# A change to a kernel

A Trainium2 kernel in Tile for eight cores. Each change is traced through the code before it is run; then its result is given, and at the end why.

## The inputs

From the reference program:

~~~python
kernel_name = 'mk_perceiver_d1_seqx_r8_d2a0ea'
~~~

The reference program's inputs, by name, type and shape, before any split over the cores:

~~~text
x: bfloat16 [128, 32, 128]
ctx_768: bfloat16 [128, 257, 96]
L0_xattn_Wq: bfloat16 [128, 1024]
L0_xattn_Wk: bfloat16 [96, 1024]
L0_xattn_Wv: bfloat16 [96, 1024]
L0_xattn_Wo: bfloat16 [1024, 128]
L0_xattn_bo: bfloat16 [128]
L0_attn_mix_k: bfloat16 [1, 1, 128]
L0_attn_mix_v: bfloat16 [1, 1, 128]
L0_attn_mix_r: bfloat16 [1, 1, 128]
L0_attn_W_key: bfloat16 [128, 128]
L0_attn_W_value: bfloat16 [128, 128]
L0_attn_W_receptance: bfloat16 [128, 128]
L0_attn_W_output: bfloat16 [128, 128]
L0_attn_time_decay: bfloat16 [16]
L0_attn_time_first: bfloat16 [16]
L0_ffn_Wr: bfloat16 [8, 128]
L0_ffn_br: bfloat16 [8]
L0_ffn_W1: bfloat16 [8, 512, 128]
L0_ffn_b1: bfloat16 [8, 512]
L0_ffn_W2: bfloat16 [8, 128, 512]
L0_ffn_b2: bfloat16 [8, 128]
~~~

## The kernel

This version passes the check below.

~~~python
from contextlib import nullcontext
from concourse import mybir
from concourse.masks import make_identity
dt = mybir.dt
F = mybir.ActivationFunctionType
A = mybir.AluOpType
AX = mybir.AxisListType
BF, FP = dt.bfloat16, dt.float32
G = 2
NB = 8
RAW = 2
SLOW = False
URG = 13
def input_shard_spec():
    ax = ("core_a", "core_b", "hbm")
    return {"x": (ax, None, None), "ctx_768": (ax, None, None)}
class K:
    pass
def load(nc, ins, cp):
    k = K()
    V, S, T, P, D = nc.vector, nc.scalar, nc.tensor, nc.gpsimd, nc.sync
    def c(shape, d, name):
        return cp.tile(shape, d, name=name)
    k.c = c
    k.x = c([128, G, 2, 128], BF, "x_in")
    k.wkT = c([128, 8, 96], BF, "wkT")
    k.wqT = c([128, 8, 128], BF, "wqT")
    k.wvT = c([128, 8, 96], BF, "wvT")
    k.ctxA = c([128, 16, 2, 128], BF, "ctxA")
    k.ctx = c([128, 16, 2, 96], BF, "ctx")
    k.cl = c([16, 96], BF, "cl")
    k.clw = c([1, RAW, 96], BF, "clw")
    k.clb = c([128, 16, 96], BF, "clb")
    k.wo = c([128, 8, 128], BF, "wo")
    k.bo_b = c([128, 128], BF, "bo_b")
    k.rwn = c([128, 4, 128], BF, "rwn")
    k.sm = c([48, 128], BF, "sm")
    k.td = c([1, 2, 16], BF, "td")
    k.wr = c([8, 129], BF, "wr")
    k.b2 = c([8, 128], BF, "b2")
    k.w1n = c([128, 32, 128], BF, "w1n")
    def ctx_load(eng, lo, hi):
        eng.dma_start(out=k.ctx[:, lo:hi].rearrange("p b j e -> p b (j e)"),
                      in_=ins["ctx_768"][lo:hi, 0:256, :].rearrange("b (p j) e -> p b (j e)", j=2))
    D.dma_start_transpose(k.wkT[:], ins["L0_xattn_Wk"][:, :])
    S.dma_start(out=k.x[:].rearrange("p a i c -> p a (i c)"),
                in_=ins["x"][:, :, :].flatten().rearrange("(a p ic) -> p a ic", a=G, p=128))
    S.dma_start(out=k.cl[:], in_=ins["ctx_768"][:, 256, :])
    D.dma_start_transpose(k.wqT[:], ins["L0_xattn_Wq"][:, :])
    for j in range(2):
        S.dma_start(out=k.ctxA[:, 0:RAW, j, 0:96],
                    in_=ins["ctx_768"][0:RAW, 0:256, :].rearrange("b (p j) e -> p b j e", j=2)[:, :, j])
    S.dma_start(out=k.clw[:], in_=ins["ctx_768"][0:RAW, 256, :].unsqueeze(0))
    D.dma_start(out=k.clb[:, RAW:], in_=ins["ctx_768"][RAW:, 256, :].partition_broadcast(128))
    ctx_load(D, RAW, 4)
    ctx_load(D, 4, 8)
    D.dma_start_transpose(k.wvT[:], ins["L0_xattn_Wv"][:, :])
    D.dma_start(out=k.wo[:], in_=ins["L0_xattn_Wo"][:, :].rearrange("(j p) c -> p j c", p=128))
    ctx_load(D, 8, 16)
    for n, w in enumerate(("W_key", "W_value", "W_receptance", "W_output")):
        D.dma_start(out=k.rwn[:, n, :], in_=ins["L0_attn_" + w][:, :])
    S.preload_act_table_set("natural_log_exp_and_others")
    return k
def load_small(nc, k, ins):
    P = nc.gpsimd
    for n, w in enumerate(("mix_k", "mix_v", "mix_r")):
        P.dma_start(out=k.sm[n:n + 1, :], in_=ins["L0_attn_" + w][0, :, :])
    P.dma_start(out=k.sm[3:35, :], in_=ins["L0_ffn_b1"][:, :].rearrange("e (c f) -> (e c) f", f=128))
    P.dma_start(out=k.td[:, 0, :], in_=ins["L0_attn_time_decay"][:].unsqueeze(0))
    P.dma_start(out=k.td[:, 1, :], in_=ins["L0_attn_time_first"][:].unsqueeze(0))
    P.dma_start(out=k.bo_b[:], in_=ins["L0_xattn_bo"][:].partition_broadcast(128))
def load_w1(nc, k, ins):
    P = nc.gpsimd
    for q in range(4):
        P.dma_start(out=k.w1n[:, 8 * q:8 * q + 8, :],
                    in_=ins["L0_ffn_W1"][2 * q:2 * q + 2, :, :].rearrange("e (c f) d -> f (e c) d", f=128))
    P.dma_start(out=k.wr[:, 0:128], in_=ins["L0_ffn_Wr"][:, :])
    P.dma_start(out=k.wr[:, 128:129], in_=ins["L0_ffn_br"][:].unsqueeze(1))
    P.dma_start(out=k.b2[:], in_=ins["L0_ffn_b2"][:, :])
def setup(nc, k, ps):
    c = k.c
    V, S, T, P, D = nc.vector, nc.scalar, nc.tensor, nc.gpsimd, nc.sync
    wz = c([128, 512], BF, "wz")
    V.memset(wz[:], 0.0)
    warm = ps.tile([128, 512], FP, name="warm", tag="psO", bufs=2)
    for _ in range(16):
        T.matmul(warm[:], lhsT=wz[:, 0:128], rhs=wz[:], start=True, stop=True)
    k.ident = c([128, 128], BF, "ident")
    make_identity(nc, k.ident[:])
    k.identf = c([128, 128], FP, "identf")
    P.tensor_copy(k.identf[:], k.ident[:])
    k.eps = c([128, 1], FP, "eps")
    V.memset(k.eps[:], 1e-5)
    V.memset(k.ctxA[:, :, :, 97:128], 0.0)
    V.memset(k.ctxA[:, :, :, 96:97], 1.0)
    k.ones = c([128, 128], BF, "ones")
    V.memset(k.ones[:], 0.0)
    V.memset(k.ones[0:1, :], 1.0)
    k.ln20 = c([128, 1], FP, "ln20")
    V.memset(k.ln20[:], -13.862943611198906)
    k.onec = c([128, 1], BF, "onec")
    V.memset(k.onec[:], 1.0)
    k.clr = c([128, RAW, 97], BF, "clr")
    V.memset(k.clr[:], 0.0)
    V.memset(k.clr[0:1, :, 96:97], 1.0)
    k.ctxT = c([128, 16, 2, 128], BF, "ctxT")
    k.M = c([128, 16, 128], BF, "M")
    V.memset(k.M[:, :, 96:128], 0.0)
    k.clT = c([128, 16], FP, "clT")
    k.clZ = c([128, 16], BF, "clZ")
    V.memset(k.clT[:], 0.0)
    V.memset(k.clZ[:], 0.0)
    k.os = [c([128, 2, 4, 128], BF, f"os{n}") for n in range(3)]
    for t in k.os:
        V.memset(t[:, :, :, 96:128], 0.0)
    k.VO = c([128, 16, 128], BF, "VO")
    V.memset(k.VO[96:128], 0.0)
    k.VOs = c([128, 128], BF, "VOs")
    V.memset(k.VOs[96:128, :], 0.0)
    k.q = [c([128, 16, 2, 128], BF, f"q{g}") for g in range(G)]
    k.OT = [c([128, NB, 512], BF, f"OT{g}") for g in range(G)]
    k.hs = [c([128, 4, 256], BF, f"hs{n}") for n in range(3)]
    k.xbo = c([128, G, 2, 128], FP, "xbo")
    k.rwT = c([128, 4, 128], BF, "rwT")
    k.woT = k.rwT[:, 3, :]
    k.w1m = c([128, 32, 128], BF, "w1m")
    k.w1T = c([128, 32, 128], BF, "w1T")
    k.w2T = c([128, 4, 1024], BF, "w2T")
    k.xn3 = [c([128, 2, 128], FP, f"xn3_{g}") for g in range(G)]
    k.x2T = [c([128, NB, 33], BF, f"x2T{g}") for g in range(G)]
    k.ekp = [c([128, NB, 33], FP, f"ekp{g}") for g in range(G)]
    k.ebp = [c([128, NB, 33], FP, f"ebp{g}") for g in range(G)]
    for g in range(G):
        for t in (k.x2T[g], k.ekp[g], k.ebp[g]):
            V.memset(t[:, :, 0:1], 0.0)
        V.memset(k.xn3[g][:, :, 0:1], 1.0)
def cl_prep(nc, k, ps):
    pc = ps.tile([96, 16], BF, name="pc", tag="mm", bufs=2)
    nc.tensor.transpose(pc[:], k.cl[:], k.ident[0:16, 0:16])
    nc.vector.tensor_copy(k.clT[0:96, :], pc[:])
    nc.vector.tensor_copy(k.clZ[0:96, RAW:], pc[:, RAW:])
def ctx_raw(nc, k, ps, lo, hi):
    for lo in range(lo, hi, 2):
        pt = ps.tile([128, 2, 2, 128], BF, name="pct", tag="mm", bufs=2)
        for b in range(2):
            for j in range(2):
                nc.tensor.transpose(pt[:, b, j, :], k.ctxA[:, lo + b, j, :], k.ident[:])
        for b in range(2):
            nc.vector.tensor_scalar(k.ctxT[:, lo + b], pt[:, b], k.clT[:, lo + b:lo + b + 1], None, A.subtract)
def ctx_sub(nc, k, lo, hi):
    nc.gpsimd.tensor_tensor(k.ctxA[:, lo:hi, :, 0:96], k.ctx[:, lo:hi],
                            k.clb[:, lo:hi].unsqueeze(2).to_broadcast([128, hi - lo, 2, 96]), A.subtract)
def ctx_tr(nc, k, lo, hi):
    nc.sync.dma_start_transpose(k.ctxT[:, lo:hi].rearrange("e b j p -> e (b j) p"),
                                k.ctxA[:, lo:hi].rearrange("p b j e -> p (b j e)"))
def fold_q(nc, k, ps):
    for t in range(2):
        pm = ps.tile([128, 2, 512], FP, name="pm", tag="S", bufs=2)
        for a in range(2):
            for q in range(4):
                h = 2 * (4 * a + q) + t
                nc.tensor.matmul(pm[:, a, 96 * q:96 * q + 96], lhsT=k.wqT[64 * t:64 * t + 64, h // 2, :],
                                 rhs=k.wkT[64 * t:64 * t + 64, h // 2, :], start=True, stop=True)
        dst = k.M[:, :, 0:96].rearrange("p (a q t) e -> p t a q e", a=2, t=2)[:, t]
        src = pm[:, :, 0:384].rearrange("p a (q e) -> p a q e", e=96)
        for a in range(2):
            if t:
                nc.scalar.activation(dst[:, a], src[:, a], F.Copy, scale=0.125)
            else:
                nc.vector.tensor_scalar(dst[:, a], src[:, a], 0.125, None, A.mult)
def fold_v(nc, k, ps):
    for j in range(4):
        pm = ps.tile([96, 4, 128], FP, name="pvo", tag="mm", bufs=2)
        for q in range(4):
            h = 2 * (4 * (j // 2) + q) + j % 2
            r0 = 64 * (h % 2)
            nc.tensor.matmul(pm[:, q, :], lhsT=k.wvT[r0:r0 + 64, h // 2, :], rhs=k.wo[r0:r0 + 64, h // 2, :],
                             start=True, stop=True)
        dst = k.VO[0:96].rearrange("p (a q t) e -> p a t q e", a=2, t=2)[:, j // 2, j % 2]
        if j == 2:
            nc.vector.tensor_copy(dst, pm[:])
        else:
            nc.scalar.activation(dst, pm[:], F.Copy)
        yield
    pm = ps.tile([96, 128], FP, name="pvs", tag="mm", bufs=2)
    for j in range(8):
        nc.tensor.matmul(pm[:], lhsT=k.wvT[:, j, :], rhs=k.wo[:, j, :], start=(j == 0), stop=(j == 7))
    nc.vector.tensor_copy(k.VOs[0:96, :], pm[:])
    yield
def prep_rwkv(nc, k, ps):
    c = k.c
    V, S, T, P, D = nc.vector, nc.scalar, nc.tensor, nc.gpsimd, nc.sync
    tdr = c([1, 2, 16, 8], BF, "tdr")
    V.tensor_copy(tdr[:], k.td[:].unsqueeze(3).to_broadcast([1, 2, 16, 8]))
    one = c([1, 1], BF, "one")
    V.memset(one[:], 1.0)
    yield
    smT = ps.tile([128, 48], BF, name="smT", tag="mm", bufs=2)
    T.transpose(smT[:, 0:35], k.sm[0:35, :], k.ident[0:35, 0:35])
    ptd = ps.tile([128, 2], FP, name="ptd", tag="psO", bufs=2)
    for n in range(2):
        T.matmul(ptd[:, n:n + 1], lhsT=tdr[:, n, :, :].rearrange("o h e -> o (h e)"), rhs=one[:],
                 start=True, stop=True)
    yield
    k.cols = c([128, 35], FP, "cols")
    V.tensor_copy(k.cols[:], smT[:, 0:35])
    k.om = c([128, 3], FP, "om")
    V.tensor_scalar(k.om[:], k.cols[:, 0:3], -1.0, 1.0, A.mult, A.add)
    k.eu = c([128, 4], FP, "eu")
    S.activation(k.eu[:, 0:2], ptd[:], F.Exp)
    S.activation(k.eu[:, 2:3], k.eu[:, 0:1], F.Exp, scale=-1.0)
    yield
    yield
    k.wc = c([128, 3], FP, "wc")
    V.tensor_scalar(k.wc[:, 0:1], k.eu[:, 2:3], 1e-7, None, A.max)
    V.tensor_tensor(k.wc[:, 1:2], k.wc[:, 0:1], k.eu[:, 1:2], A.mult)
    V.tensor_scalar(k.wc[:, 2:3], k.wc[:, 0:1], 1e-6, None, A.mult)
    dec = c([128, 33], FP, "dec")
    V.tensor_scalar(dec[:], k.tio[:], k.eu[:, 0:1], 87.3, A.mult, A.is_le)
    V.tensor_scalar(dec[:], dec[:], k.wc[:, 0:1], None, A.mult)
    V.memset(dec[:, 0:1], 0.0)
    V.memset(dec[:, 32:33], 0.0)
    k.dec1 = dec
    yield
def pool_pre(nc, k):
    c, P = k.c, nc.gpsimd
    k.tio = c([128, 33], FP, "tio")
    P.iota(k.tio[:], [[1, 33]], base=0, channel_multiplier=0, allow_small_or_imprecise_dtypes=True)
    k.blk = c([128, 128], BF, "blk")
    P.memset(k.blk[:], 1.0)
    bv = k.blk[:].rearrange("p (h e) -> p h e", e=8)
    P.affine_select(out=bv, in_=bv, pattern=[[-8, 16], [0, 8]], compare_op=A.is_ge, fill=0.0, base=0,
                    channel_multiplier=1)
    P.affine_select(out=bv, in_=bv, pattern=[[8, 16], [0, 8]], compare_op=A.is_ge, fill=0.0, base=7,
                    channel_multiplier=-1)
    k.rank = c([128, 8], FP, "rk")
    P.iota(k.rank[:], [[-1, 8]], base=8, channel_multiplier=0, allow_small_or_imprecise_dtypes=True)
def pool_rwkv(nc, k):
    c, P = k.c, nc.gpsimd
    P.tensor_tensor(k.xbo[:].rearrange("p a i c -> p (a i) c"), k.x[:].rearrange("p a i c -> p (a i) c"),
                    k.bo_b[:].unsqueeze(1).to_broadcast([128, 2 * G, 128]), A.add)
    k.wA = c([128, 3, 128], BF, "wA")
    k.wB = c([128, 3, 128], BF, "wB")
    for w, m in ((k.wA, k.cols), (k.wB, k.om)):
        P.tensor_tensor(w[:], k.rwT[:, 0:3, :], m[:, 0:3].unsqueeze(2).to_broadcast([128, 3, 128]), A.mult)
    k.dec = c([128, NB, 33], FP, "dec8")
    P.tensor_copy(k.dec[:], k.dec1[:].unsqueeze(1).to_broadcast([128, NB, 33]))
def pool_w1(nc, k):
    c, P = k.c, nc.gpsimd
    k.wrm = c([8, 128], FP, "wrm")
    for q in range(4):
        sl = slice(8 * q, 8 * q + 8)
        P.tensor_tensor(k.w1m[:, sl, 1:128], k.w1n[:, sl, 1:128],
                        k.w1n[:, sl, 0:1].to_broadcast([128, 8, 127]), A.subtract)
        P.tensor_copy(k.w1m[:, sl, 0], k.cols[:, 3 + 8 * q:11 + 8 * q])
    P.tensor_tensor(k.wrm[:], k.wr[:, 0:128], k.wr[:, 0:1].to_broadcast([8, 128]), A.subtract)
    P.tensor_copy(k.wrm[:, 0:1], k.wr[:, 128:129])
def w1_tr(nc, k, q):
    sl = slice(8 * q, 8 * q + 8)
    nc.sync.dma_start_transpose(k.w1T[:, sl, :], k.w1m[:, sl, :].rearrange("f n d -> f (n d)"))
def w2_tr(nc, k, ins, q):
    nc.sync.dma_start_transpose(k.w2T[:, :, 256 * q:256 * q + 256],
                                ins["L0_ffn_W2"][2 * q:2 * q + 2, :, :].rearrange("e d f -> (e d) f"))
def prep_router(nc, k, ps):
    pw = ps.tile([128, 8], FP, name="pw", tag="mm", bufs=2)
    nc.tensor.transpose(pw[:], k.wrm[:], k.identf[0:8, 0:8])
    k.wrh = k.c([128, 8], BF, "wrh")
    k.wrl = k.c([128, 8], BF, "wrl")
    nc.vector.tensor_copy(k.wrh[:], pw[:])
    nc.vector.tensor_tensor(k.wrl[:], pw[:], k.wrh[:], A.subtract)
def behind(tc, later, earlier):
    tc.add_manual_dep(later.ins, earlier.ins.name, mybir.DependencyInfo(
        mybir.DependencyClass.NoSync, mybir.DependencyReason.DATA), reason="order")
def ln_stats(nc, k, wp, src):
    V, S = nc.vector, nc.scalar
    st = wp.tile([128, 2, 6], FP, name="st")
    mv = wp.tile([128, 2, 2], FP, name="mv")
    for i in range(2):
        V.bn_stats(st[:, i, :], src[:, i, :])
    for i in range(2):
        V.bn_aggr(mv[:, i, :], st[:, i, :])
    rs = wp.tile([128, 2, 2], FP, name="rs")
    S.activation(rs[:, :, 0], mv[:, :, 1], F.Ln, bias=k.eps[:])
    S.activation(rs[:, :, 1], rs[:, :, 0], F.Exp, scale=-0.5)
    return mv, rs
def ln_apply(nc, src, dst, mr, c0=0):
    mv, rs = mr
    for i in range(2):
        nc.vector.tensor_scalar(dst[:, i, c0:], src[:, i, c0:], mv[:, i, 0:1], rs[:, i, 1:2], A.subtract, A.mult)
def qproj(nc, k, g, wp, ps, first):
    V, S, T, P = nc.vector, nc.scalar, nc.tensor, nc.gpsimd
    mr = ln_stats(nc, k, wp, k.x[:, g])
    yield
    yield
    xn = wp.tile([128, 2, 128], BF, name="xn")
    ln_apply(nc, k.x[:, g], xn, mr)
    yield
    pt = ps.tile([128, 2, 128], BF, name="pt", tag="mm", bufs=2)
    for i in range(2):
        T.transpose(pt[:, i, :], xn[:, i, :], k.ident[:])
    yield
    xnT = wp.tile([128, 256], BF, name="xnT")
    V.tensor_copy(xnT[:], pt[:].rearrange("p i n -> p (i n)"))
    yield
    q = k.q[g]
    if first:
        plan = ((0, 4, "S", S), (4, 2, "mm", V), (6, 4, "S", S), (10, 2, "mm", V), (12, 2, "psO", V), (14, 2, "psO", S))
    else:
        plan = [(h, 2, "mm", (S, V)[h // 2 % 2]) for h in range(0, 16, 2)]
    for h, n, tag, eng in plan:
        pq = ps.tile([128, n, 256], FP, name="pq" + tag, tag=tag, bufs=2)
        for u in range(n):
            T.matmul(pq[:, u, :], lhsT=k.M[:, h + u, :], rhs=xnT[:], start=True, stop=True)
        yield
        dst = q[:, h:h + n].rearrange("e h i p -> e h (i p)")
        if eng is S:
            S.activation(dst, pq[:], F.Copy)
        else:
            V.tensor_copy(dst, pq[:])
        yield
class Attn:
    def __init__(self, nc, k, wp, ps, slow):
        self.nc, self.k, self.wp, self.ps, self.slow = nc, k, wp, ps, slow
        self.s, self.p, self.nm = {}, {}, {}
    def S(self, b):
        nc, k, wp, ps = self.nc, self.k, self.wp, self.ps
        V, S, T = nc.vector, nc.scalar, nc.tensor
        q = k.q[b // NB]
        bl = b % NB
        cs = slice(16 * bl, 16 * bl + 16)
        sT = self.s[b] = ps.tile([128, 2, 512], FP, name="sT", tag="S", bufs=2)
        if self.slow:
            nm = wp.tile([128, 4], FP, name="nm")
            nmb = self.nm[b] = wp.tile([128, 4], BF, name="nmb")
            qb = wp.tile([128, 16, 2, 16], BF, name="qb")
            V.tensor_copy(qb[:], q[:, :, :, cs])
            qf = qb[:].rearrange("e h i p -> e (h i p)")
            for t in range(4):
                sn = ps.tile([128, 256], FP, name="sn", tag="mm", bufs=2)
                T.matmul(sn[:], lhsT=qf[:, 128 * t:128 * t + 128],
                         rhs=k.ctxT[:, b].rearrange("e j p -> e (j p)"), start=True, stop=True)
                V.tensor_reduce(nm[:, t:t + 1], sn[:], AX.X, A.max)
            V.tensor_scalar(nmb[:], nm[:], 0.0, -1.0, A.max, A.mult)
        for j in range(2):
            T.matmul(sT[:, j, :], lhsT=k.ctxT[:, b, j, :], rhs=q[:, :, :, cs], start=True, stop=not self.slow)
            if self.slow:
                for t in range(4):
                    T.matmul(sT[:, j, 128 * t:128 * t + 128], lhsT=nmb[:, t:t + 1].to_broadcast([128, 128]),
                             rhs=k.ident[:], start=False, stop=(t == 3))
    def E(self, b):
        pT = self.p[b] = self.wp.tile([128, 2, 512], BF, name="pT")
        for j in range(2):
            self.nc.scalar.activation(pT[:, j, :], self.s[b][:, j, :], F.Exp)
    def O(self, b):
        nc, k, wp, ps = self.nc, self.k, self.wp, self.ps
        V, S, T = nc.vector, nc.scalar, nc.tensor
        raw, pT = b < RAW, self.p[b]
        o = self.o = ps.tile([128, 4, 97], FP, name="o", tag="psO", bufs=2)
        if self.slow:
            nmb = self.nm[b]
            el = ps.tile([1, 4, 128], FP, name="el", tag="mm", bufs=2)
            for t in range(4):
                T.matmul(el[:, t, :], lhsT=nmb[:, t:t + 1], rhs=k.ident[:], start=True, stop=True)
            er = wp.tile([1, 4, 128], BF, name="er")
            S.activation(er[:], el[:], F.Exp)
            self.last = wp.tile([128, 4], FP, name="last")
            S.activation(self.last[:], nmb[:], F.Exp)
        if raw:
            if self.slow:
                for t in range(4):
                    T.matmul(o[:, t, :], lhsT=er[:, t, :], rhs=k.clr[0:1, b, :], start=(t == 0), stop=False,
                             skip_group_check=True)
            else:
                T.matmul(o[:], lhsT=k.ones[:], rhs=k.clr[:, b, :].unsqueeze(1).to_broadcast([128, 4, 97]),
                         start=True, stop=False, skip_group_check=True)
        elif not self.slow:
            T.matmul(o[:, :, 96], lhsT=k.ones[:], rhs=k.ones[:, 0:4], start=True, stop=False, skip_group_check=True)
        for j in range(2):
            for t in range(4):
                T.matmul(o[:, t, :], lhsT=pT[:, j, 128 * t:128 * t + 128], rhs=k.ctxA[:, b, j, 0:97],
                         start=(self.slow and not raw and t == 0 and j == 0), stop=(j == 1), skip_group_check=True)
    def N1(self, b):
        k, o = self.k, self.o
        V = self.nc.vector
        r = k.r[:, b, :]
        if self.slow and b >= RAW:
            V.tensor_tensor(r, o[:, :, 96], self.last[:], A.add)
            V.reciprocal(r, r)
        else:
            V.reciprocal(r, o[:, :, 96])
    def N2(self, b):
        k, o = self.k, self.o
        self.nc.vector.tensor_tensor(k.os[(b // 2) % 3][:, b % 2, :, 0:96], o[:, :, 0:96],
                                     k.r[:, b, :].unsqueeze(2).to_broadcast([128, 4, 96]), A.mult)
    def late(self, b):
        return b % NB >= NB - (2, 4)[b // NB]
    def Xd(self, b):
        os, bl = self.k.os[(b // 2) % 3], b % NB
        self.nc.sync.dma_start_transpose(
            self.k.OT[b // NB][:, bl - 1:bl + 1, :].rearrange("e b (t n) -> e (b t) n", t=4),
            os[:].rearrange("n b t e -> n (b t e)"))
    def Xp(self, b):
        os, bl = self.k.os[(b // 2) % 3], b % NB
        pz = self.ps.tile([128, 4, 128], BF, name="pz", tag="psO", bufs=2)
        for t in range(4):
            self.nc.tensor.transpose(pz[:, t, :], os[:, bl % 2, t, :], self.k.ident[:])
        dst = self.k.OT[b // NB][:, bl, :]
        self.nc.scalar.activation(dst, pz[:].rearrange("e t n -> e (t n)"), F.Copy)
def rwkv(nc, k, g, wp, ps, at, x1s, x2s):
    V, S, T, P = nc.vector, nc.scalar, nc.tensor, nc.gpsimd
    if g == 0:
        yT = ps.tile([128, 2, 128], FP, name="yT", tag="mm", bufs=2)
    else:
        yT2 = ps.tile([128, 2, 512], FP, name="yT", tag="S", bufs=2)
        yT = yT2[:, 0, 0:256].rearrange("c (i n) -> c i n", i=2)
    OTv = k.OT[g][:].rearrange("e b (h i p) -> e h i b p", h=16, i=2)
    yv = (yT[:] if g == 0 else yT).rearrange("c i (b p) -> c i b p", b=NB)
    cl = k.clZ[:, g * NB:g * NB + NB].unsqueeze(1).unsqueeze(3).to_broadcast([128, 2, NB, 16])
    for lo, hi in ((0, 4), (4, 8)):
        T.matmul(yv[:, :, lo:hi], lhsT=k.VOs[:], rhs=cl[:, :, lo:hi], start=(lo == 0), stop=False,
                 skip_group_check=True)
        for h in range(16):
            T.matmul(yv[:, :, lo:hi], lhsT=k.VO[:, h, :], rhs=OTv[:, h, :, lo:hi], start=False, stop=(h == 15),
                     skip_group_check=True)
            if h == 7:
                yield
        if lo == 0:
            yield
    yield
    yS = wp.tile([128, 2, 128], FP, name="yS")
    S.activation(yS[:], yT[:] if g == 0 else yT, F.Copy)
    yield
    y = ps.tile([128, 2, 128], FP, name="y", tag=("mm", "psO")[g], bufs=2)
    for i in range(2):
        T.transpose(y[:, i, :], yS[:, i, :], k.identf[:])
    yield
    x1 = wp.tile([128, 2, 128], FP, name="x1")
    x1s[g] = x1
    V.tensor_tensor(x1[:], y[:], k.xbo[:, g], A.add)
    mr = ln_stats(nc, k, wp, x1)
    yield
    yield
    xn = wp.tile([128, 2, 128], BF, name="xn2")
    ln_apply(nc, x1, xn, mr)
    yield
    pt = ps.tile([128, 2, 256], BF, name="pt2", tag="mm", bufs=2)
    for i in range(2):
        T.transpose(pt[:, i, 0:128], xn[:, i, :], k.ident[:])
    yield
    x2T, ekp, ebp = k.x2T[g], k.ekp[g], k.ebp[g]
    for i in range(2):
        V.tensor_copy(x2T[:, :, 1:33].rearrange("c b (p i) -> c b p i", i=2)[:, :, :, i],
                      pt[:, i, 0:128].rearrange("c (b p) -> c b p", p=16))
    yield
    cur, prev = x2T[:, :, 1:33], x2T[:, :, 0:32]
    kv = ps.tile([128, 2, 256], FP, name="kv", tag="mm", bufs=2)
    pr = ps.tile([128, 256], FP, name="pr", tag="mm", bufs=2)
    for n, o in ((0, kv[:, 0, :]), (1, kv[:, 1, :]), (2, pr[:])):
        T.matmul(o, lhsT=k.wA[:, n, :], rhs=cur, start=True, stop=False)
        T.matmul(o, lhsT=k.wB[:, n, :], rhs=prev, start=False, stop=True)
    yield
    ek = wp.tile([128, 256], BF, name="ek")
    S.activation(ek[:], kv[:, 0, :], F.Exp)
    rc = wp.tile([128, 256], FP, name="rc")
    S.activation(rc[:], pr[:], F.Exp, scale=-1.0)
    P.tensor_scalar(rc[:], rc[:], 1e18, None, A.min)
    num0 = wp.tile([128, 256], FP, name="num0")
    V.tensor_tensor(ekp[:, :, 1:33], kv[:, 1, :].rearrange("c (b t) -> c b t", b=NB),
                    ek[:].rearrange("c (b t) -> c b t", b=NB), A.mult)
    P.tensor_scalar(num0[:].rearrange("c (b t) -> c b t", b=NB), ekp[:, :, 1:33], k.wc[:, 1:2], None, A.mult)
    yield
    eb = ps.tile([128, 256], FP, name="eb", tag="mm", bufs=2)
    T.matmul(eb[:], lhsT=k.blk[:], rhs=ek[:], start=True, stop=True)
    yield
    za = wp.tile([128, NB, 33], FP, name="za")
    zb = wp.tile([128, NB, 33], FP, name="zb")
    fl = lambda t: t[:].rearrange("c b t -> c (b t)")
    v3 = lambda t: t[:].rearrange("c (b t) -> c b t", b=NB)
    S.activation(ebp[:, :, 1:33], eb[:].rearrange("c (b t) -> c b t", b=NB), F.Copy)
    S.activation(rc[:], rc[:], F.Ln, bias=1.0)
    V.tensor_tensor_scan(fl(za), fl(ekp), fl(k.dec), 0.0, A.add, A.mult)
    V.tensor_tensor_scan(fl(zb), fl(ebp), fl(k.dec), 0.0, A.add, A.mult)
    yield
    yield
    S.activation(rc[:], rc[:], F.Exp, scale=-1.0)
    den = wp.tile([128, 256], FP, name="den")
    num = wp.tile([128, 256], FP, name="num")
    V.scalar_tensor_tensor(v3(den), ebp[:, :, 1:33], k.wc[:, 1:2], zb[:, :, 0:32], A.mult, A.add)
    V.tensor_scalar(den[:], den[:], k.wc[:, 2:3], None, A.max)
    S.activation(den[:], den[:], F.Ln, scale=2.0 ** -20)
    S.activation(den[:], den[:], F.Exp, scale=-1.0, bias=k.ln20[:])
    yield
    P.tensor_tensor(v3(num), v3(num0), za[:, :, 0:32], A.add)
    P.tensor_tensor(num[:], num[:], rc[:], A.mult)
    yield
    yield
    rw = wp.tile([128, 2, 128], BF, name="rw")
    V.tensor_tensor(rw[:], num[:].rearrange("c (q i) -> c i q", i=2), den[:].rearrange("c (q i) -> c i q", i=2),
                    A.mult)
    yield
    po = ps.tile([128, 2, 128], FP, name="po2", tag="mm", bufs=2)
    for i in range(2):
        T.matmul(po[:, i, :], lhsT=rw[:, i, :], rhs=k.woT, start=True, stop=True)
    yield
    x2 = wp.tile([128, 2, 128], FP, name="x2")
    x2s[g] = x2
    V.tensor_tensor(x2[:], po[:], x1[:], A.add)
    yield
class Ffn:
    def __init__(self, nc, k, g, wp, ps, x2, outb, split):
        self.nc, self.k, self.g, self.wp, self.ps, self.x2, self.outb = nc, k, g, wp, ps, x2, outb
        self.split, self.hp, self.hs, self.y = split, {}, {}, {}
    def pre1(self):
        nc, k, g, wp, ps, x2 = self.nc, self.k, self.g, self.wp, self.ps, self.x2
        V, S, T = nc.vector, nc.scalar, nc.tensor
        mr = ln_stats(nc, k, wp, x2)
        yield
        ln_apply(nc, x2, k.xn3[g], mr, c0=1)
        pt = ps.tile([128, 2, 128], FP, name="pt3", tag="mm", bufs=2)
        for i in range(2):
            T.transpose(pt[:, i, :], k.xn3[g][:, i, :], k.identf[:])
        yield
        self.xb = wp.tile([128, 256], BF, name="xb")
        V.tensor_copy(self.xb[:], pt[:].rearrange("p i n -> p (i n)"))
        self.xl = wp.tile([128, 256], BF, name="xl")
        V.tensor_tensor(self.xl[:], pt[:].rearrange("p i n -> p (i n)"), self.xb[:], A.subtract)
        yield
    def pre2(self):
        nc, k, g, wp, ps = self.nc, self.k, self.g, self.wp, self.ps
        V, S, T = nc.vector, nc.scalar, nc.tensor
        pl = ps.tile([128, 2, 8], FP, name="plg", tag="mm", bufs=2)
        for i in range(2):
            ti = slice(128 * i, 128 * i + 128)
            T.matmul(pl[:, i, :], lhsT=self.xb[:, ti], rhs=k.wrh[:], start=True, stop=False)
            T.matmul(pl[:, i, :], lhsT=self.xb[:, ti], rhs=k.wrl[:], start=False, stop=False)
            T.matmul(pl[:, i, :], lhsT=self.xl[:, ti], rhs=k.wrh[:], start=False, stop=True)
        mx = wp.tile([128, 2], FP, name="mx")
        lg = wp.tile([128, 2, 8], FP, name="lg")
        V.tensor_reduce(mx[:], pl[:], AX.X, A.max)
        V.tensor_tensor(lg[:], pl[:], mx[:].unsqueeze(2).to_broadcast([128, 2, 8]), A.is_equal)
        V.tensor_tensor(lg[:], lg[:], k.rank[:].unsqueeze(1).to_broadcast([128, 2, 8]), A.mult)
        mx2 = wp.tile([128, 2], FP, name="mx2")
        V.tensor_reduce(mx2[:], lg[:], AX.X, A.max)
        self.oh = wp.tile([128, 2, 8], FP, name="oh")
        ohb = wp.tile([128, 2, 8], BF, name="ohb")
        V.tensor_tensor(self.oh[:], lg[:], mx2[:].unsqueeze(2).to_broadcast([128, 2, 8]), A.is_equal)
        V.tensor_copy(ohb[:], self.oh[:])
        yield
        poh = ps.tile([8, 256], BF, name="poh", tag="mm", bufs=2)
        for i in range(2):
            T.transpose(poh[:, 128 * i:128 * i + 128], ohb[:, i, :], k.ident[:])
        yield
        ohT = wp.tile([8, 256], BF, name="ohT")
        V.tensor_copy(ohT[:], poh[:])
        yield
        pb = ps.tile([128, 2, 128], FP, name="pb", tag="mm", bufs=2)
        for i in range(2):
            T.matmul(pb[:, i, :], lhsT=ohT[:, 128 * i:128 * i + 128], rhs=k.b2[:], start=True, stop=True)
        yield
        V.tensor_tensor(self.acc[:], pb[:], self.acc[:], A.add)
        yield
    def W1(self, e):
        k, ps = self.k, self.ps
        if self.split:
            self.hp[e] = [ps.tile([128, 2, 256], FP, name="hp" + t, tag=t, bufs=2) for t in ("S", "mm")]
            out = [self.hp[e][q // 2][:, q % 2, :] for q in range(4)]
        else:
            self.hp[e] = ps.tile([128, 4, 256], FP, name="hp", tag="S", bufs=2)
            out = [self.hp[e][:, q, :] for q in range(4)]
        for q in range(4):
            self.nc.tensor.matmul(out[q], lhsT=k.w1T[:, 4 * e + q, :], rhs=self.xb[:], start=True, stop=True)
    def R(self, e):
        hs = self.hs[e] = self.k.hs[e % 3]
        S, V = self.nc.scalar, self.nc.vector
        if self.split:
            S.activation(hs[:, 0:2], self.hp[e][0][:], F.Relu)
            if e not in (0, 7):
                S.activation(hs[:, 2:4], self.hp[e][1][:], F.Relu)
            else:
                V.tensor_scalar(hs[:, 2:4], self.hp[e][1][:], 0.0, None, A.max)
        else:
            S.activation(hs[:], self.hp[e][:], F.Relu)
    def W2(self, e):
        k, hs = self.k, self.hs[e]
        y = self.y[e] = self.ps.tile([128, 2, 128], FP, name="yf", tag="psO", bufs=2)
        for i in range(2):
            for q in range(4):
                self.lw = self.nc.tensor.matmul(y[:, i, :], lhsT=hs[:, q, 128 * i:128 * i + 128],
                                      rhs=k.w2T[:, q, 128 * e:128 * e + 128], start=(q == 0), stop=(q == 3))
    def Y(self, e):
        y = self.y[e]
        if e == 0:
            self.acc = self.wp.tile([128, 2, 128], FP, name="acc")
        acc = self.acc
        for i in range(2):
            self.nc.vector.scalar_tensor_tensor(self.outb.o(self.g, i) if e == 7 else acc[:, i, :], y[:, i, :],
                                                self.oh[:, i, e:e + 1], (acc if e else self.x2)[:, i, :],
                                                A.mult, A.add)
def adv(gens, n=1):
    while n and gens:
        try:
            next(gens[0])
            n -= 1
        except StopIteration:
            gens.pop(0)
def both(a, b):
    live = [a, b]
    while live:
        for g in list(live):
            try:
                next(g)
                yield
            except StopIteration:
                live.remove(g)
def drain(gens):
    while gens:
        adv(gens)
def mark(nc, k, wp, flag):
    V = nc.vector
    ok = wp.tile([128, 64], BF, name="ok")
    V.tensor_scalar(ok[:], k.r[:].rearrange("p b t -> p (b t)"), 1e-25, None, A.is_ge)
    V.tensor_reduce(flag, ok[:], AX.X, A.min)
def unsafe(nc, k, wp, ps, flags, bad):
    V, T = nc.vector, nc.tensor
    ok = wp.tile([128, 8], BF, name="okc")
    V.tensor_copy(ok[:], flags)
    yield
    pf = ps.tile([1, 8], FP, name="pf", tag="mm", bufs=2)
    T.matmul(pf[:], lhsT=k.onec[:], rhs=ok[:], start=True, stop=True)
    yield
    mn = wp.tile([1, 1], FP, name="mn")
    V.tensor_reduce(mn[:], pf[:], AX.X, A.min)
    V.tensor_scalar(bad[:], mn[:], 127.5, None, A.is_lt)
    yield
class Ends:
    def __init__(self, tc, cp, out):
        self.tc, self.nc = tc, tc.nc
        self.of = out[:, :, :].flatten().rearrange("(r a p ic) -> a p r ic", r=8, a=G, p=128)
        self.mine = [cp.tile([128, 258], BF, name=f"mine{g}") for g in range(G)]
        self.every = [cp.tile([128, 8, 258], BF, name=f"every{g}") for g in range(G)]
    def o(self, g, i):
        return self.mine[g][:, 128 * i:128 * i + 128]
    def send(self, g):
        src, dst = self.mine[g], self.every[g]
        with self.tc.collective(replica_groups=[list(range(8))], shared_outs=[dst[:]], sems=1) as cc:
            cc.remote_dma_broadcast_einops(dst[:], src[:], remote_sem=cc.sems[0], repeat="R p f -> S p R f")
            cc.wait_inc(cc.sems[0], 16, acquire=[dst[:]])
        self.nc.sync.dma_start(out=self.of[g], in_=dst[:, :, 0:256])
def again(nc, k, wp, ps, outb):
    at = Attn(nc, k, wp, ps, True)
    for b in range(16):
        at.S(b)
        at.E(b)
        at.O(b)
        at.N1(b)
        at.N2(b)
        at.Xp(b)
    x1, x2 = [None] * G, [None] * G
    for g in range(G):
        drain([rwkv(nc, k, g, wp, ps, at, x1, x2)])
        f = Ffn(nc, k, g, wp, ps, x2[g], outb, False)
        drain([f.pre1()])
        p2 = f.pre2()
        next(p2)
        for e in range(8):
            f.W1(e)
            f.R(e)
            f.W2(e)
            f.Y(e)
            if e == 3:
                drain([p2])
def body(tc, nc, k, ins, wp, ps, outb, slow, man):
    V, S, T, P, D = nc.vector, nc.scalar, nc.tensor, nc.gpsimd, nc.sync
    at = Attn(nc, k, wp, ps, slow)
    x1, x2 = [None] * G, [None] * G
    setup(nc, k, ps)
    load_small(nc, k, ins)
    pool_pre(nc, k)
    q0 = qproj(nc, k, 0, wp, ps, True)
    adv([q0], 5)
    fold_q(nc, k, ps)
    V.tensor_copy(k.clr[0:1, :, 0:96], k.clw[:])
    cl_prep(nc, k, ps)
    ctx_raw(nc, k, ps, 0, RAW)
    drain([q0])
    for lo, hi in ((2, 4), (4, 8), (8, 12)):
        ctx_sub(nc, k, lo, hi)
    load_w1(nc, k, ins)
    ctx_sub(nc, k, 12, 16)
    tr = D.dma_start_transpose
    sp = {0: [lambda: ctx_tr(nc, k, 8, 12)],
          1: [lambda: tr(k.rwT[:], k.rwn[:].rearrange("o n c -> o (n c)")), lambda: ctx_tr(nc, k, 12, 16)],
          2: [lambda: w2_tr(nc, k, ins, 0)], 4: [lambda: w2_tr(nc, k, ins, 1)],
          6: [lambda: w2_tr(nc, k, ins, 2)], 7: [lambda: w2_tr(nc, k, ins, 3)],
          8: [lambda: w1_tr(nc, k, 0)], 10: [lambda: w1_tr(nc, k, 1)],
          12: [lambda: w1_tr(nc, k, 2)], 13: [lambda: w1_tr(nc, k, 3)]}
    ctx_tr(nc, k, 2, 4)
    ctx_tr(nc, k, 4, 8)
    fv = fold_v(nc, k, ps)
    adv([fv], 2)
    at.S(0)
    at.E(0)
    at.S(1)
    drain([fv])
    drain([prep_rwkv(nc, k, ps)])
    man.__exit__(None, None, None)
    man = tc.manual_schedule(engines={mybir.EngineType.SP, mybir.EngineType.Pool})
    man.__enter__()
    fill = [qproj(nc, k, 1, wp, ps, False)]
    r0, r1 = rwkv(nc, k, 0, wp, ps, at, x1, x2), rwkv(nc, k, 1, wp, ps, at, x1, x2)
    for b in range(16):
        if b == 4:
            pool_rwkv(nc, k)
            pool_w1(nc, k)
        if b == 8:
            drain(fill)
            fill.append(r0)
        with tc.high_priority() if b >= URG else nullcontext():
            if b + 1 < 16:
                at.E(b + 1)
            at.O(b)
        if b == 6:
            drain(fill)
        with tc.high_priority() if b >= URG else nullcontext():
            if b + 2 < 16:
                at.S(b + 2)
            if b > 0 and at.late(b - 1):
                at.Xp(b - 1)
        adv(fill, 1)
        with tc.high_priority() if b >= URG else nullcontext():
            at.N1(b)
        adv(fill, 1)
        with tc.high_priority() if b >= URG else nullcontext():
            at.N2(b)
        if not at.late(b) and b % 2:
            at.Xd(b)
        for f in sp.get(b, []):
            f()
        adv(fill, 3 if b < 6 else 2)
    prep_router(nc, k, ps)
    with tc.high_priority():
        at.Xp(15)
    drain(fill)
    man.__exit__(None, None, None)
    fill = [r1]
    adv(fill, 10)
    f = Ffn(nc, k, 0, wp, ps, x2[0], outb, False)
    drain([f.pre1()])
    p2 = f.pre2()
    for e in range(8):
        if e == 5:
            for g in range(G):
                nc.gpsimd.memset(outb.mine[g][:, 256:258], 1.0)
            mark(nc, k, wp, outb.mine[0][:, 256:257])
        adv(fill, 4)
        f.W1(e)
        f.R(e)
        f.W2(e)
        if e == 0:
            next(p2)
        f.Y(e)
        if e == 3:
            drain([p2])
        if e == 4:
            drain(fill)
            f1 = Ffn(nc, k, 1, wp, ps, x2[1], outb, True)
            fill = [f1.pre1()]
    drain(fill)
    outb.send(0)
    f = f1
    p2 = f.pre2()
    bad = wp.tile([1, 1], dt.int32, name="bad")
    chk = [unsafe(nc, k, wp, ps, outb.every[0][:, :, 256], bad)]
    with tc.manual_schedule():
        f.W1(0)
        f.R(0)
        f.W1(1)
        next(p2)
        for e in range(8):
            f.W2(e)
            if e < 7:
                f.R(e + 1)
            f.Y(e)
            if e < 6:
                f.W1(e + 2)
            adv([p2], 1)
            if e > 2:
                adv(chk, 1)
    outb.send(1)
    with tc.If(nc.values_load(bad[0:1, 0:1], min_val=0, max_val=1) != 0):
        again(nc, k, wp, ps, outb)
        outb.send(0)
        outb.send(1)
def kernel(tc, ins, outs):
    nc = tc.nc
    out = outs[0]
    with tc.sbuf_pool(name="cst", bufs=1) as cp, tc.sbuf_pool(name="wrk", bufs=2) as wp, \
            tc.psum_pool(name="ps", bufs=1) as ps:
        outb = Ends(tc, cp, out)
        man = tc.manual_schedule()
        man.__enter__()
        k = load(nc, ins, cp)
        k.tc = tc
        k.r = cp.tile([128, 16, 4], FP, name="r_all")
        body(tc, nc, k, ins, wp, ps, outb, SLOW, man)
~~~

## The check

Each version is built for the chip and then run in the instruction-level simulator with its race detector on. The run must end, and the outputs must be finite and agree with the reference within bounds. A version can fail by a data race, a semaphore race, a deadlock, NaN or inf, wrong values, a read of memory that it has not written, or a refusal by the build. The simulator fills memory that was never written with NaN and refuses most reads of bytes that still belong to an earlier tile. Tile gives a tile its slot at its first write; tiles of one tag take their slots in the order in which the code first writes them, while other ready work may be reordered; a deadlock over slots is found when the kernel is built. The race detector takes semaphore waits and drains, with what follows from them, as order. Queue order serves between TensorE's matmuls and transposes, except in the row-tile case below; on another engine it does not order a compute instruction's write after an earlier compute instruction's read, whatever the distance. It also counts as data races, when nothing orders them, two engines on one PSUM bank and 32-partition quadrant, reads included; two matmuls from different row tiles of one tiling mode into one bank and quadrant; and two Pool instructions in which different Q7 cores both read or both write the same 16 partitions, the cores being counted from each operand's start partition. A wait on an engine's compute instruction covers its earlier compute instructions. Most reads of SBUF or PSUM bytes last written under another tensor's name are refused, padding included.

## Change 1, to the kernel above

~~~diff
--- before.py
+++ after.py
@@ -56,9 +56,7 @@
     ctx_load(D, 4, 8)
     D.dma_start_transpose(k.wvT[:], ins["L0_xattn_Wv"][:, :])
     D.dma_start(out=k.wo[:], in_=ins["L0_xattn_Wo"][:, :].rearrange("(j p) c -> p j c", p=128))
-    ctx_load(D, 8, 16)
-    for n, w in enumerate(("W_key", "W_value", "W_receptance", "W_output")):
-        D.dma_start(out=k.rwn[:, n, :], in_=ins["L0_attn_" + w][:, :])
+    k.ctx_load = ctx_load
     S.preload_act_table_set("natural_log_exp_and_others")
     return k
 def load_small(nc, k, ins):
@@ -695,7 +693,10 @@
           8: [lambda: w1_tr(nc, k, 0)], 10: [lambda: w1_tr(nc, k, 1)],
           12: [lambda: w1_tr(nc, k, 2)], 13: [lambda: w1_tr(nc, k, 3)]}
     ctx_tr(nc, k, 2, 4)
+    k.ctx_load(D, 8, 16)
     ctx_tr(nc, k, 4, 8)
+    for n, w in enumerate(("W_key", "W_value", "W_receptance", "W_output")):
+        D.dma_start(out=k.rwn[:, n, :], in_=ins["L0_attn_" + w][:, :])
     fv = fold_v(nc, k, ps)
     adv([fv], 2)
     at.S(0)
~~~

### Trace

1. Hunk by hunk.
   - Hunk 1, in `load`: removes `ctx_load(D, 8, 16)`, which fills `k.ctx[:, 8:16]` (all 128 partitions, two rows of 96 bf16 per batch), and the four DMAs that fill `k.rwn`. The closure is kept as `k.ctx_load = ctx_load`.
   - Hunk 2, in `body`: issues `k.ctx_load(D, 8, 16)` on the SP queue between `ctx_tr(nc, k, 2, 4)` and `ctx_tr(nc, k, 4, 8)`, then the four `k.rwn` DMAs after the second transpose. No pool tag, PSUM bank, shape or explicit semaphore changes.

2. Does the stored closure still work? `ctx_load` takes `(eng, lo, hi)` and captures `k` and `ins` from `load`. `k.ctx_load` is set on the instance, so no `self` is inserted, and `k.ctx_load(D, 8, 16)` binds eng=SP, lo=8, hi=16. In `body`, `D` is `nc.sync` and `ins` is a parameter. The destination is `k.ctx[:, 8:16]` as `[128, 8, 192]`; the source is `ins["ctx_768"][8:16, 0:256, :]` as `[8, 128, 192]` rearranged to p first. The operand is the same as before, so it is legal.

3. `k.rwn`: who reads it, and when? The only reader is `tr(k.rwT[:], k.rwn[:].rearrange("o n c -> o (n c)"))` in `sp[1]`, called at b = 1 of the main loop. The new writes are traced before `fold_v`, hence before the loop. All four slices n = 0..3 are written ahead of that transpose in code order, and a read-after-write dependency is recorded. The readers of `k.rwT` (`pool_rwkv` at b = 4, and `k.woT` later) follow the transpose. This move closes.

4. `k.ctx[:, 8:16]`: who reads it, and when? The reader is `ctx_sub`:
   `nc.gpsimd.tensor_tensor(k.ctxA[:, lo:hi, :, 0:96], k.ctx[:, lo:hi], ...)`.
   The calls in `body` run in this order:
   - `for lo, hi in ((2, 4), (4, 8), (8, 12)): ctx_sub(nc, k, lo, hi)`
   - `load_w1(nc, k, ins)`
   - `ctx_sub(nc, k, 12, 16)`
   - the `sp` table, which holds lambdas only
   - `ctx_tr(nc, k, 2, 4)`
   - `k.ctx_load(D, 8, 16)`

5. The subtractions by hand.
   - First trip, (2, 4): `k.ctx[:, 2:4]` was written by `ctx_load(D, RAW, 4)` in `load`. Good.
   - Middle trip, (4, 8): written by `ctx_load(D, 4, 8)`. Good.
   - Third trip, (8, 12): writers of `k.ctx` traced so far cover 2:4 and 4:8 only. Indices 8..11 have none.
   - The call (12, 16): indices 12..15 have no writer either.

6. Could another statement fill these bytes earlier? `setup` memsets `k.ctxA` columns 96:128 and many other tiles, never `k.ctx`. `k.clb[:, RAW:]` is a separate tile and is still loaded. The raw path writes `k.ctxA[:, 0:RAW]`, not `k.ctx`. Nothing else writes `k.ctx`.

7. Could the scheduler put the load ahead of the subtraction? Dependencies come from the access history in traced order. When `ctx_sub(8, 12)` is traced there is no earlier write of those bytes, so no read-after-write wait exists. When the load is traced later, the read is already recorded, so the load is ordered after it as write-after-read. The section is also under `tc.manual_schedule()`. The load therefore follows the Pool reads on any order that respects the tracking; this is an ordered wrong direction, so a race is not what shows.

8. Does that write-after-read create a cycle? SP: `ctx_tr(2, 4)` waits for Pool's subtraction of 2:4; the load waits for the subtractions of 8:12 and 12:16. Those Pool instructions wait for `k.clb`, issued earlier on SP, and for earlier Pool work; they wait for nothing later on SP. No cycle, so the kernel reaches the bad read rather than stopping.

9. Consequence. Pool reads 4 × 2 × 96 bf16 elements per partition from `k.ctx[:, 8:12]` that hold the simulator's NaN fill. If the read itself were let through, `k.ctxA[:, 8:12, :, 0:96]` would be NaN, `ctx_tr(8, 12)` at b = 0 would carry it to `k.ctxT`, and `at.S(8)` into the scores. The NaN is a symptom; the read of unwritten bytes is met first.

10. Weighing. The `k.rwn` move is sound. The `ctx_load(D, 8, 16)` move places the only writer of `k.ctx[:, 8:16]` after both of its readers, certainly on every schedule. The forecast is a read of never-written memory at `ctx_sub(nc, k, 8, 12)`; a report as NaN is the less likely label for the same fault.

Verdict before the run: it reads memory that it has not written, or goes out of bounds (chance of passing: 2 in 100).

### Result

The version read memory that it had not written, or went out of bounds.

~~~text
concourse.bass_interp.WorkerFailure: Worker process crashed during simulation: 1 (exit code 1), 2 (exit code 1), 3 (exit code 1), 4 (exit code 1), 5 (exit code 1), 6 (exit code 1), 7 (exit code 1), 8 (exit code 1)
Worker 1 raised RuntimeError: Attempt to read data for sbuf tensor ctx_114 (id: 15) accessed memory that's uninitialized
(The other workers' errors are in this exception's `raised`, and on stderr.)
~~~

## Trying a fix

Step 5 found this fault: `ctx_114` is the tile named "ctx", `k.ctx`, and the uninitialized bytes are its batches 8..11, read by `ctx_sub(nc, k, 8, 12)`. Batches 12..15 have the same slip. Both subtractions must follow the load in the code.

~~~diff
--- before.py
+++ after.py
@@ -682,8 +682,6 @@
     ctx_raw(nc, k, ps, 0, RAW)
     drain([q0])
-    for lo, hi in ((2, 4), (4, 8), (8, 12)):
+    for lo, hi in ((2, 4), (4, 8)):
         ctx_sub(nc, k, lo, hi)
-    load_w1(nc, k, ins)
-    ctx_sub(nc, k, 12, 16)
     tr = D.dma_start_transpose
     sp = {0: [lambda: ctx_tr(nc, k, 8, 12)],
@@ -695,4 +693,7 @@
     ctx_tr(nc, k, 2, 4)
     k.ctx_load(D, 8, 16)
+    ctx_sub(nc, k, 8, 12)
+    load_w1(nc, k, ins)
+    ctx_sub(nc, k, 12, 16)
     ctx_tr(nc, k, 4, 8)
     for n, w in enumerate(("W_key", "W_value", "W_receptance", "W_output")):
~~~

Both late subtractions now come after the load in the code, so each waits for its bytes. Pool keeps its former order and SP keeps the changed one. The new Pool wait on the load closes no cycle: on SP only `ctx_tr(nc, k, 2, 4)` is newly ahead, and it needs a subtraction already issued. No space or count changes. The remaining risk is a second fault hidden by the first, which looks small. Chance of passing: 93 in 100.

The patched version passed the check.

The pass confirms that the read of unwritten bytes is gone, that no second fault lay behind it and that no deadlock arose; the patched version was not run on a chip. The patch cures the fault and keeps both moves of the change. The Pool DMAs of `load_w1` keep their place behind `ctx_sub(nc, k, 8, 12)`, which now waits for the late load.

## Why change 1 failed

The rule comes from the code and the result: dependencies follow the order in which accesses are written, so a load written after its reader becomes a write after a read, and the reader gets no wait. Before the change, `ctx_load(D, 8, 16)` stood in `load`, which `kernel` calls before `body`, so every subtraction had its load in front of it.

A chip would be harmed too (inferred, not run): it would subtract from whatever bytes SBUF held, and `k.ctxT` and `k.ctxA` for batches 8 to 15 would be wrong, and nothing in the kernel would report it.

The trace in hindsight. The forecast was right. Steps 4 and 5 decided it, by listing the `ctx_sub` calls against the writers of `k.ctx`. The result settles the closing doubt of step 10: the uninitialized read is reported, not NaN. It also bears out step 8's claim that nothing stops the kernel earlier, since the simulation reached the read. The `k.rwn` move, closed in step 3, stays after the early transposes in the patched version too.

To carry over. When a load is moved later in a Tile kernel, list by index range every reader that needs the loaded bytes and check that each is written after the load; a reader left in front gets no wait for it and reads what an earlier write left there or, as here, unwritten bytes.
